# A change to a kernel

A Trainium2 kernel in raw Bass. Each change is traced through the code before it is run; then its result is given, and at the end why.

## The inputs

The reference program's inputs, by name, type and shape:

~~~text
L0_attn_x: float32 [8, 512, 128]
L0_attn_wq: float32 [1024, 128]
L0_attn_wk: float32 [1024, 128]
L0_attn_wv: float32 [1024, 128]
L0_attn_wo: float32 [128, 1024]
L0_ffn_ew: float32 [6, 3]
L0_ffn_act_w: float32 [6]
L0_ffn_We: float32 [20, 128, 128]
L0_ffn_be: float32 [20, 128]
L0_ffn_Wq: float32 [6, 128, 128]
L0_ffn_Wk: float32 [6, 128, 128]
L0_ffn_Wv: float32 [6, 128, 128]
L0_ffn_Wo: float32 [6, 128, 128]
L0_ffn_ln_g: float32 [128]
L0_ffn_ln_b: float32 [128]
~~~

## The kernel

This version passes the check below. Parts that the changes do not touch are left out, as marked.

~~~python
from contextlib import ExitStack
import numpy as np
import concourse.bass as bass
import concourse.mybir as mybir
F32 = mybir.dt.float32
BF16 = mybir.dt.bfloat16
F32R = mybir.dt.float32r
ACT = mybir.ActivationFunctionType
ALU = mybir.AluOpType
AX = mybir.AxisListType
P = 128
B, S, D = 8, 512, 128
CH = S // P
# ... lines 14 to 66 left out
def fold_weights(nc, ew, act_w, We, be, Wq, Wk, Wv, Wo, folded):
# ... lines 68 to 70 left out
    with ExitStack() as ctx:
        def sb(name, shape, dt=F32):
            return ctx.enter_context(nc.sbuf_tensor(name, shape, dt))
        def sem(name):
            return ctx.enter_context(nc.semaphore(name))
# ... lines 76 to 82 left out
        ident = sb("f_ident", [P, P])
# ... lines 84 to 88 left out
        ps_t = [ctx.enter_context(nc.psum_tensor(f"f_pt{i}", [P, 512], F32)) for i in range(2)]
        ps_w = [ctx.enter_context(nc.psum_tensor(f"f_pw{i}", [P, 512], F32)) for i in range(2)]
        ps_b = ctx.enter_context(nc.psum_tensor("f_pb", [P, 512], F32))
# ... lines 92 to 111 left out
        BO = BIAS + 3 * CELLS
# ... lines 113 to 126 left out
        def _(pool):
            pool.memset(ident[:, :], 0.0).then_inc(ident_ready, 1)
            pool.wait_ge(ident_ready, 1)
            pool.affine_select(out=ident[:, :], in_=ident[:, :], compare_op=ALU.not_equal, fill=1.0, base=0,
                               pattern=[[-1, P]], channel_multiplier=1).then_inc(ident_ready, 1)
        @block.tensor
        def _(pe):
            pe.wait_ge(loaded, 16 * LOADS)
            pe.wait_ge(ident_ready, 2)
            pe.transpose(ps_b[:, 0:n_edges], be_rows[:, :], ident[0:n_edges, 0:n_edges]).then_inc(be_turned, 1)
            def weights(c):
                return w_qk[:, 0, c, :], w_qk[:, 1, c, :], w4[:, 2, c, :]
            for c in range(CELLS + 1):
                if c < CELLS:
                    if c >= 2:
                        pe.wait_ge(weT_ready, c - 1)
                    for n, e in enumerate(edges[c]):
                        mm = pe.transpose(ps_t[c % 2][:, n * P:(n + 1) * P], we[:, e, :], ident[:, :])
                    mm.then_inc(we_turned, 1)
                if c >= 1:
# ... lines 147 to 152 left out
                    for n in range(3):
                        mm = pe.matmul(ps_w[b % 2][:, n * P:(n + 1) * P], weT[:, b % 2, n, :], weights(b)[n],
                                       start=True, stop=True)
                    mm.then_inc(products, 1)
            pe.wait_ge(be_ready, 1)
            for c in range(CELLS):
                for n, e in enumerate(edges[c]):
                    at = BIAS + n * CELLS + c
                    mm = pe.matmul(ps_b[:, at:at + 1], weights(c)[n], be_cols[:, e:e + 1], start=True, stop=True)
            mm.then_inc(biases, 1)
            pe.wait_ge(bv_ready, 1)
            pe.wait_ge(qk_bias_ready, 2)
            for c in range(CELLS):
                mm = pe.matmul(ps_b[:, BO + c:BO + c + 1], w4[:, 3, c, :], bv[:, c:c + 1], start=True, stop=True)
            mm.then_inc(bo_product, 1)
        @block.scalar
        def _(act):
            act.wait_ge(loaded, 16 * LOADS)
            for n in range(2):
                for c in range(CELLS):
                    i = act.activation(w_qk[:, n, c, :].rearrange("p (a d h) -> p a d h", a=2, h=4),
                                       w4[:, n, c, :].rearrange("p (a h d) -> p a d h", a=2, h=4), ACT.Copy)
            i.then_inc(reordered, 1)
            for c in range(CELLS):
# ... lines 177 to 179 left out
                act.activation(weT[:, c % 2, :, :], ps_t[c % 2][:, 0:3 * P].rearrange("p (n k) -> p n k", n=3),
                               ACT.Copy).then_inc(weT_ready, 1)
        @block.vector
        def _(dve):
# ... lines 184 to 188 left out
            def scale(c, col, src, by, also=1.0):
                return dve.tensor_scalar(out[:, c, col:col + P], src, by, also, ALU.mult, ALU.mult)
            for c in range(CELLS):
# ... lines 192 to 194 left out
                i = dve.tensor_tensor(out=bq[:, c:c + 1], in0=be_cols[:, e:e + 1], in1=ew_t[:, 3 * c:3 * c + 1],
                                      op=ALU.mult)
# ... lines 197 to 206 left out
            dve.tensor_tensor(out=bv[:, :], in0=bias(2), in1=ew_of[:, 2, :], op=ALU.mult).then_inc(bv_ready, 1)
            dve.tensor_tensor(out=out[:, :, C_QK + 2 * P], in0=bias(1), in1=ew_of[:, 1, :],
                              op=ALU.mult).then_inc(qk_bias_ready, 1)
            dve.scalar_tensor_tensor(out=out[:, :, C_QK + 2 * P + 1], in0=bias(0), scalar=DH ** -0.5,
                                     in1=ew_of[:, 0, :], op0=ALU.mult, op1=ALU.mult).then_inc(qk_bias_ready, 1)
            dve.wait_ge(bo_product, 1)
            dve.tensor_tensor(out=bo[:, :], in0=ps_b[:, BO:BO + CELLS], in1=aw_t[:, :],
                              op=ALU.mult).then_inc(bo_scaled, 1)
# ... lines 215 to 218 left out
def ffn(nc, name, sems, x_in, x_out, ln_g, ln_b, folded, first_group, groups):
# ... lines 220 to 222 left out
    with ExitStack() as ctx:
        def sb(what, shape, dt=F32):
            return ctx.enter_context(nc.sbuf_tensor(f"{name}_{what}", shape, dt))
        def bank(what, dt=F32, n=512):
            return ctx.enter_context(nc.psum_tensor(f"{name}_{what}", [P, n], dt))
        def sem(what):
            return sems(f"ffn_{what}")
        def own_sem(what):
            return ctx.enter_context(nc.semaphore(f"{name}_{what}"))
        nodes = sb("nodes", [P, STREAMS * SLOTS, S])
        queries = [sb(f"queries{p}", [2 * HEAD_ROWS, H // 2, S]) for p in range(2)]
        keys = [sb(f"keys{p}", [2 * HEAD_ROWS, H // 2, S]) for p in range(2)]
        q_parts = [sb(f"q_parts{p}", [P, 2, S], F32R) for p in range(2)]
        k_parts = [sb(f"k_parts{p}", [P, 2, S], F32R) for p in range(2)]
        values = [sb(f"values{p}", [P, CH, H, 2 * DH]) for p in range(2)]
        v_source = [sb(f"v_source{p}", [P, S]) for p in range(2)]
        probs = [sb(f"probs{g}", [P, 4, CH, S]) for g in range(2)]
# ... lines 240 to 242 left out
        mixed = [sb(f"mixed{g}", [P, S]) for g in range(2)]
        inv_sum = sb("inv_sum", [P, 2, CH, 4])
        ctx_tok = sb("ctx_tok", [P, CH, H, DH])
        ctx_feat = sb("ctx_feat", [P, S])
# ... lines 247 to 249 left out
        ident = sb("ident", [P, P])
        zero = sb("zero", [P, S], BF16)
# ... lines 252 to 260 left out
        score_bank = [score_pair[i // 2][:, (i % 2) * S:(i % 2 + 1) * S] for i in range(CH)]
        shifted_bank = [bank(f"shifted{i}") for i in range(2)]
        mix_bank = bank("mix")
        work_bank = bank("work")
# ... lines 265 to 279 left out
        shifted_ready, exp_done = sem("shifted_ready"), sem("exp_done")
# ... lines 281 to 285 left out
        mix_turned, inv_done, ctx_done = sem("mix_turned"), sem("inv_done"), sem("ctx_done")
# ... lines 287 to 334 left out
        def max_events(j, pair):
            if j < 0:
                return max_events(j + H, pair) - MAX_EVENTS
            return 2 * j + j // 2 + (1, 3 if j % 2 else 2)[pair]
# ... lines 339 to 341 left out
        def _(pe):
            pe.wait_ge(consts_ready, 2)
            readers = []
            def claim_work():
                for r in readers:
                    wait(pe, *r)
            def to_work(*last_readers):
                readers[:] = last_readers
            def neg_turn(step, t, j):
# ... lines 351 to 354 left out
                claim_work()
                wait(pe, neg_split, st, tt, 4, u + 1)
                pe.transpose(work_bank[0:16, 0:P],
                             neg_parts[u % 2][:, :, :].rearrange("p n c -> p (n c)").bitcast(F32),
                             ident[:, :]).then_inc(neg_turned, 1)
                to_work((neg_copied, st, tt, 4, u + 1))
            def work(step, t, j, between):
                before, after = step.at(-2), step.at(2)
                tb, ta = (None if t is None else t - 2), (None if t is None else t + 2)
                if j == 0 and runs(t, 0):
                    claim_work()
                    wait(pe, v_source_ready, step, t, 1, 1)
                    wait(pe, wv_loaded[step.par], step, t, 16, 16, Step.half_count)
                    for c in range(CH):
                        mm = pe.matmul(work_bank[:, c * P:(c + 1) * P], v_source[step.par][:, c * P:(c + 1) * P],
                                       w_v[step.par][:, :], start=True, stop=True)
                    mm.then_inc(v_product, 1)
                    to_work((v_ready, step, t, 1, 1))
                if j in (1, 2) and runs(t, -2):
                    claim_work()
                    wait(pe, mixed_ready, before, tb, 2, j)
                    for c in range(CH):
                        mm = pe.transpose(work_bank[:, c * P:(c + 1) * P], mixed[j - 1][:, c * P:(c + 1) * P],
                                          ident[:, :])
                    mm.then_inc(mix_turned, 1)
                    to_work((ctx_done, before, tb, 2, j))
                if j == 3 and runs(t, -2):
                    claim_work()
                    for c in range(CH):
                        mm = pe.transpose(work_bank[:, c * P:(c + 1) * P],
                                          ctx_tok[:, c, :, :].rearrange("p h d -> p (h d)"), ident[:, :])
                    mm.then_inc(ctx_turned, 1)
                    to_work((ctx_ready, before, tb, 1, 1))
                if j == 4 and runs(t, -2):
                    claim_work()
                    wait(pe, wn_loaded[step.par], before, tb, 16, 16, Step.half_count)
                    wn = w_node[step.par]
                    pe.matmul(work_bank[:, :], wn[:, 0:P], nodes[:, before.node(q_slot), :], start=True, stop=False)
                    pe.matmul(work_bank[:, :], wn[:, P:2 * P], ctx_feat[:, :], start=False, stop=True)\
                        .then_inc(node_product, 1)
                    to_work((node_ready, before, tb, 1, 1))
                if j == 5 and runs(t, 2):
                    claim_work()
# ... lines 398 to 400 left out
                    pe.matmul(work_bank[:, :], w_qk[step.par][:, 0:P], nodes[:, after.node(k_slot), :],
                              start=True, stop=True).then_inc(k_product, 1)
                    to_work((k_hi, after, ta, 1, 1), (k_left, after, ta, 1, 1))
                if j == 6 and runs(t, 2):
                    claim_work()
                    wait(pe, node_ready, after, ta, 1, 1 - STREAMS)
                    pe.matmul(work_bank[:, :], w_qk[step.par][:, P:2 * P], nodes[:, after.node(q_slot), :],
                              start=True, stop=True).then_inc(q_product, 1)
                    to_work((q_hi, after, ta, 1, 1), (q_left, after, ta, 1, 1))
            def scores(step, t, j, i):
# ... lines 411 to 417 left out
                rows = slice(HEAD_ROWS * (j // 4), HEAD_ROWS * (j // 4) + SCORE_ROWS)
                mm = pe.matmul(score_bank[i], q[rows, j % 4, i * P:(i + 1) * P].bitcast(F32R),
                               k[rows, j % 4, :].bitcast(F32R), start=True, stop=True)
                if i % 2 or (j % 2 and i == 2):
                    mm.then_inc(scores_ready, 1)
            def shifted(step, t, j, i):
# ... lines 424 to 427 left out
                wait(pe, exp_done, st, tt, 32, 4 * h + i - 1)
# ... lines 429 to 432 left out
                rows = slice(HEAD_ROWS * (h // 4), HEAD_ROWS * (h // 4) + SHIFT_ROWS)
                pe.matmul(shifted_bank[i % 2][:, :], k[rows, h % 4, i * P:(i + 1) * P].bitcast(F32R),
                          q[rows, h % 4, :].bitcast(F32R), start=True, stop=True).then_inc(shifted_ready, 1)
            def mix(step, t, j):
# ... lines 437 to 443 left out
                wait(pe, exp_done, st, tt, 32, 16 * g + 12 + c + 1)
                for h in range(4):
                    mm = pe.matmul(mix_bank[32 * h:32 * h + 32, :], values[st.par][:, c, 4 * g + h, :],
                                   probs[g][:, h, c, :], start=(c == 0), stop=(c == CH - 1))
                mm.then_inc(mix_done, 1)
# ... lines 449 to 460 left out
            def inputs(group):
                for s in range(STREAMS):
                    pe.wait_ge(in_normed, half_norm(group * STREAMS + s))
                    for c in range(CH):
                        mm = pe.transpose(score_bank[s][:, c * P:(c + 1) * P], tokens[s][:, c, :], ident[:, :])
                    mm.then_inc(in_turned, 1)
# ... lines 467 to 476 left out
            for n in range(2 * STREAMS):
# ... lines 478 to 480 left out
                for c in range(CH):
                    cols = slice(c * P, (c + 1) * P)
                    src = tokens[s][:, c, :] if group == 0 else nodes[:, s * SLOTS + OUT_SLOT, cols]
                    mm = pe.transpose(score_bank[s][:, cols], src, ident[:, :])
                mm.then_inc(out_turned, 1)
        @block.scalar
        def _(act):
            def exp(step, t, j, i):
# ... lines 489 to 496 left out
                act.activation(probs[g][:, h % 4, i, :], shifted_bank[i % 2][:, :], ACT.Exp).then_inc(exp_done, 1)
            def mixed_out(step, t, j):
# ... lines 499 to 506 left out
                act.activation(mixed[g][:, :], mix_bank[:, :], ACT.Copy).then_inc(mixed_ready, 1)
            def neg_copy(step, t, j):
# ... lines 509 to 514 left out
                act.activation(neg_rows[u % 2][:, :], work_bank[0:16, 0:P], ACT.Copy).then_inc(neg_copied, 1)
            def work(step, t, j):
                before, after = step.at(-2), step.at(2)
                tb, ta = (None if t is None else t - 2), (None if t is None else t + 2)
                if j == 0 and runs(t, 0):
                    wait(act, v_product, step, t, 1, 1)
                    wait(act, mix_done, step, t, 8, -8)
                    act.activation(values[step.par][:, :, :, 0:DH],
                                   work_bank[:, :].rearrange("p (c h d) -> p c h d", c=CH, h=H),
                                   ACT.Copy).then_inc(v_ready, 1)
                if j == 3 and runs(t, -2):
                    wait(act, ctx_turned, before, tb, 1, 1)
                    wait(act, node_product, before, tb, 1, 0)
                    act.activation(ctx_feat[:, :], work_bank[:, :], ACT.Copy).then_inc(ctx_ready, 1)
                if j == 4 and runs(t, -2):
                    wait(act, node_product, before, tb, 1, 1)
                    act.activation(nodes[:, before.node(out_slot), :], work_bank[:, :], ACT.Identity,
                                   bias=w_node[step.par][:, 2 * P:2 * P + 1]).then_inc(node_ready, 1)
                for jj, product, parts, hi, col in ((5, k_product, k_parts, k_hi, 2 * P),
                                                    (6, q_product, q_parts, q_hi, 2 * P + 1)):
                    if j == jj and runs(t, 2):
# ... lines 536 to 538 left out
                        act.activation(parts[step.par][:, 0, :], work_bank[:, :], ACT.Identity,
# ... lines 540 to 556 left out
            def inputs(group):
                spreads(group * STREAMS, 0)
                for s in range(STREAMS):
                    act.wait_ge(in_turned, half_norm(group * STREAMS + s))
                    dst = nodes[:, s * SLOTS, :] if group == 0 else tokens[s][:, :, :].rearrange("p c n -> p (c n)")
                    act.activation(dst, score_bank[s], ACT.Copy).then_inc(in_ready, 1)
# ... lines 563 to 568 left out
        def _(dve):
            def maxima(step, t, j):
                if not runs(t, 0):
                    return
                for p in range(2):
# ... lines 574 to 578 left out
                    for n in range(parts):
                        dve.wait_ge(scores_ready, step.count(MAX_EVENTS, max_events(j, p) - (parts - 1 - n)))
                        width = 2 // parts
                        dve.tensor_reduce(neg_max[u % 2][:, col + n:col + n + width],
                                          score_pair[p][:, n * S:(n + width) * S].rearrange("p (c k) -> p c k", c=width),
                                          AX.X, ALU.max, negate=True).then_inc(max_done, 1)
            def work(step, t, j):
                before, after = step.at(-2), step.at(2)
                tb, ta = (None if t is None else t - 2), (None if t is None else t + 2)
                if j in (1, 2) and runs(t, -2):
                    g = j - 1
                    turned = work_bank[:, :].rearrange("p (c h n) -> p c h n", c=CH, h=4)
                    wait(dve, mix_turned, before, tb, 2, g + 1)
                    dve.reciprocal(inv_sum[:, g, :, :], turned[:, :, :, DH]).then_inc(inv_done, 1)
                    wait(dve, inv_done, before, tb, 2, g + 1)
                    wait(dve, ctx_turned, before, tb, 1, 0)
                    dve.tensor_tensor(out=ctx_tok[:, :, 4 * g:4 * g + 4, :], in0=turned[:, :, :, 0:DH],
                                      in1=inv_sum[:, g, :, :].unsqueeze(3).broadcast_to([P, CH, 4, DH]),
                                      op=ALU.mult).then_inc(ctx_done, 1)
                for jj, parts, hi, left, col in ((5, k_parts, k_hi, k_left, 2 * P),
                                                 (6, q_parts, q_hi, q_left, 2 * P + 1)):
                    if j == jj and runs(t, 2):
                        wait(dve, hi, after, ta, 1, 1)
                        dve.scalar_tensor_tensor(out=parts[step.par][:, 1, :], in0=work_bank[:, :],
# ... lines 603 to 623 left out
            def inputs(group):
# ... lines 625 to 628 left out
                for s in range(STREAMS):
                    n = group * STREAMS + s
                    dve.wait_ge(spread_done, norm(n))
                    dve.reciprocal(inv_spread[:, s, :], spread[:, s, :]).then_inc(inv_spread_done, 1)
                    dve.wait_ge(inv_spread_done, norm(n))
                    for c in range(CH):
                        i = dve.tensor_scalar(tokens[s][:, c, :], tokens[s][:, c, :], moments[:, s, c, 0:1],
                                              inv_spread[:, s, c:c + 1], ALU.subtract, ALU.mult)
                    i.then_inc(in_normed, 1)
            def second_inputs():
# ... lines 639 to 642 left out
                dve.tensor_scalar(gain[:, :], gain[:, :], 0.5, None, ALU.mult)
                dve.tensor_scalar(offset[:, :], offset[:, :], 0.5, None, ALU.mult).then_inc(halves_ready, 1)
# ... lines 645 to 647 left out
            for group in range(2):
# ... lines 649 to 652 left out
                for s in range(STREAMS):
                    n = group * STREAMS + s
                    dve.wait_ge(spread_done, norm(2 * STREAMS + n))
                    dve.reciprocal(inv_spread[:, s, :], spread[:, s, :]).then_inc(inv_spread_done, 1)
                    if group == 1:
                        dve.wait_ge(out_summed, half_norm(s))
                    for c in range(CH):
                        i = dve.scalar_tensor_tensor(out=tokens[s][:, c, :],
                                                     in0=score_bank[s][:, c * P:(c + 1) * P],
                                                     scalar=moments[:, s, c, 0:1], in1=gain[:, :],
                                                     op0=ALU.subtract, op1=ALU.mult)
# ... lines 664 to 668 left out
                    for c in range(CH):
                        cols = slice(c * P, (c + 1) * P)
                        i = dve.scalar_tensor_tensor(out=res[:, cols], in0=tokens[s][:, c, :],
                                                     scalar=inv_spread[:, s, c:c + 1], in1=res[:, cols],
                                                     op0=ALU.mult, op1=ALU.add)
                    i.then_inc(out_summed, 1)
        @block.gpsimd
        def _(pool):
# ... lines 677 to 715 left out
            pool.memset(ident[:, :], 0.0).then_inc(ident_zeroed, 1)
            pool.wait_ge(ident_zeroed, 1)
            pool.affine_select(out=ident[:, :], in_=ident[:, :], compare_op=ALU.not_equal, fill=1.0, base=0,
# ... lines 719 to 721 left out
            for n in range(2 * STREAMS):
# ... lines 723 to 727 left out
                pool.tensor_tensor(out=res, in0=res, in1=offset[:, :].unsqueeze(1).broadcast_to([P, CH, P]),
                                   op=ALU.add).then_inc(res_offset, 1)
        @block.sync
        def _(sp):
# ... lines 732 to 743 left out
            def place_qk(step, t, j):
# ... lines 745 to 748 left out
                par, rows = nxt.par, slice(HEAD_ROWS * half, HEAD_ROWS * (half + 1))
# ... lines 750 to 797 left out
AH, AD = 16, 64
PAIRS = AH // 2
ROPE_THETA = 10000.0
TILES = AH * AD // P
MASKED = -1e30
SCORE_LOADS = (((0, 0), (2, P)), ((1, 0),), ((3, 0),))
P_AT = (0, P, 3 * P, 6 * P)
TURN_LOADS = (((0, 0),), ((1, 0), (3, 3 * P)), ((2, 0),))
TURN_WIDTH = (S, S, 2 * P)
PT_AT = {0: 0, 1: S, 3: S + 3 * P, 2: 2 * S}
P_COLS = 10 * P
def rope_tables():
    inv = (1.0 / np.float32(ROPE_THETA) ** (np.arange(0, AD, 2, dtype=np.float32) / np.float32(AD))).astype(np.float32)
    angle = np.outer(inv, np.arange(S, dtype=np.float32)).astype(np.float32)
    cos, sin = np.cos(angle).astype(np.float32), np.sin(angle).astype(np.float32)
    return np.concatenate([cos] * 4), np.concatenate([-sin, sin] * 2)
def attention(nc, x_in, x_out, wq, wk, wv, wo, cos, sin, batches):
    with ExitStack() as ctx:
        def sb(what, shape, dt=F32):
            return ctx.enter_context(nc.sbuf_tensor(f"a_{what}", shape, dt))
        def bank(what):
            return ctx.enter_context(nc.psum_tensor(f"a_{what}", [P, 512], F32))
        def sem(what):
            return ctx.enter_context(nc.semaphore(f"a_{what}"))
        raw_w = [sb(f"raw_w{n}", [P, TILES, P]) for n in range(4)]
        w_q, w_k, w_v, w_o = turned_w = [sb(f"w_{n}", [P, TILES, P]) for n in "qkvo"]
        cos_k, sin_k, cos_q, sin_q = (sb(n, [P, S]) for n in ("cos_k", "sin_k", "cos_q", "sin_q"))
        ident = sb("ident", [P, P])
        ident_h = sb("ident_h", [P, P], BF16)
        causal = sb("causal", [P, P], BF16)
        eps = sb("eps", [P, 1])
        zero = sb("zero", [P, S], BF16)
        tokens = sb("tokens", [P, batches, CH, P])
        stats = sb("stats", [P, batches, CH, 6])
        moments = sb("moments", [P, batches, CH, 2])
        spread = sb("spread", [P, batches, CH])
        inv_spread = sb("inv_spread", [P, batches, CH])
        x_all = sb("x_all", [P, batches, S])
        x_now = sb("x_now", [P, S])
        q_raw, k_raw, q_swap, k_swap, q_cos, k_cos = (
            sb(n, [P, S]) for n in ("q_raw", "k_raw", "q_swap", "k_swap", "q_cos", "k_cos"))
        q_rot = [[sb(f"q_rot{p}{a}", [P, S]) for a in range(2)] for p in range(2)]
        k_rot = [sb(f"k_rot{p}", [P, S]) for p in range(2)]
# ... lines 841 to 847 stand in the diff
        result = sb("result", [P, CH, P])
        score_bank = [bank(f"score{i}") for i in range(3)]
        turn_bank = [bank(f"turn{i}") for i in range(2)]
        ctx_bank, out_bank, work_bank = bank("ctx"), bank("out"), bank("work")
        loaded, consts = sem("loaded"), sem("consts")
        zeros_ready, tables_ready = sem("zeros_ready"), sem("tables_ready")
        ident_zeroed, causal_zeroed = sem("ident_zeroed"), sem("causal_zeroed")
        w_turned, w_ready = sem("w_turned"), sem("w_ready")
        tok_loaded = [sem(f"tok_loaded{half}") for half in range(2)]
        stats_done, moments_done, spread_done = sem("stats_done"), sem("moments_done"), sem("spread_done")
        inv_spread_done, normed, turned_in, x_all_ready = (
            sem("inv_spread_done"), sem("normed"), sem("turned_in"), sem("x_all_ready"))
        x_now_ready = sem("x_now_ready")
        product, work_out = sem("product"), sem("work_out")
# ... lines 862 to 868 stand in the diff
        block = ctx.enter_context(nc.Block())
        LOADS = 6
        CONSTS = 3
        def pair(b, n, per=1, extra=0):
            return b * (PAIRS * per) + (n * per + extra)
        def head(b, n, a, per=1, extra=0):
            return b * (2 * PAIRS * per) + ((2 * n + a) * per + extra)
        def first_batch(b):
            return isinstance(b, int) and b == 0
        def stages(engine, stage):
            stage(0, 0, before=False)
            with engine.Fori(0, batches - 1) as b:
                for n in range(1, PAIRS + 1):
                    stage(b, n)
            for n in range(1, PAIRS - 1):
                stage(batches - 1, n)
            stage(batches - 1, PAIRS - 1, ahead=False)
            stage(batches - 1, PAIRS, this=False, ahead=False)
        halves = (slice(0, batches // 2), slice(batches // 2, batches))
        @block.sync
        def _(sp):
            x_src = x_in.rearrange("b (c p) d -> p b c d", p=P)
            x_dst = x_out.rearrange("b (c p) d -> p b c d", p=P)
            for half, part in enumerate(halves):
                sp.dma_start(tokens[:, part, :, :].rearrange("p b c d -> p (b c) d"),
                             x_in[part, :, :].rearrange("b (c p) d -> p (b c) d", p=P)).then_inc(tok_loaded[half], 16)
            for n, w in enumerate((wq, wk, wv)):
                sp.dma_start(raw_w[n][:, :, :], w.rearrange("(t p) d -> p t d", p=P)).then_inc(loaded, 16)
            sp.dma_start(raw_w[3][:, :, :], wo.rearrange("d (t p) -> d t p", p=P)).then_inc(loaded, 16)
            sp.dma_start(cos_k[:, :], cos).then_inc(loaded, 16)
            sp.dma_start(sin_k[:, :], sin).then_inc(loaded, 16)
            def swap(job_pair, in_loop):
                for which, (dst, src) in enumerate(((q_swap, q_raw), (k_swap, k_raw))):
                    wait_apart(sp, (loaded, 16 * LOADS), work_out, job_pair(3, which + 1))
                    if in_loop:
                        wait_apart(sp, (loaded, 16 * LOADS), q_ready if which == 0 else k_ready, job_pair(1, 0))
# ... lines 905 to 908 left out
            def stage(b, n, this=True, ahead=True, before=True):
                if ahead:
                    swap(lambda per, extra: pair(b, n + 1, per, extra), True)
                if n == PAIRS:
                    wait_apart(sp, (loaded, 16 * LOADS), summed, b + 2)
                    sp.dma_start(x_dst[:, b, :, :], result[:, :, :]).then_inc(stored, 16)
                    wait_apart(sp, (loaded, 16 * LOADS), stored, b * 16 + 16)
                    if this:
# ... lines 917 to 919 left out
        def _(pool):
            pool.memset(zero[:, :], 0.0)
            pool.memset(ident[:, :], 0.0).then_inc(ident_zeroed, 1)
            pool.wait_ge(ident_zeroed, 1)
            pool.affine_select(out=ident[:, :], in_=ident[:, :], compare_op=ALU.not_equal, fill=1.0, base=0,
                               pattern=[[-1, P]], channel_multiplier=1).then_inc(ident_zeroed, 1)
            pool.wait_ge(ident_zeroed, 2)
            pool.tensor_copy(ident_h[:, :], ident[:, :]).then_inc(consts, 1)
# ... lines 928 to 931 left out
            def sin_parts(job_pair):
                for which, (tile, table) in enumerate(((q_swap, sin_q), (k_swap, sin_k))):
                    pool.wait_ge(swapped[which], job_pair(64, 64))
                    pool.tensor_tensor(out=tile[:, :], in0=tile[:, :], in1=table[:, :], op=ALU.mult)\
# ... lines 936 to 946 left out
            def stage(b, n, this=True, ahead=True, before=True):
                if ahead:
                    if n == PAIRS - 1:
                        take_batch(b + 1, pair(b, PAIRS, 3, 0))
                    sin_parts(lambda per, extra: pair(b, n + 1, per, extra))
            stages(pool, stage)
        @block.tensor
        def _(pe):
            pe.wait_ge(consts, CONSTS)
            pe.wait_ge(loaded, 16 * LOADS)
            for w in range(4):
                for half in range(2):
# ... lines 959 to 961 left out
                    for t in range(4):
                        mm = pe.transpose(turn_bank[half][:, t * P:(t + 1) * P], raw_w[w][:, 4 * half + t, :],
                                          ident[:, :])
                    mm.then_inc(w_turned, 1)
            def inputs(part):
                for b in range(part.start, part.stop):
                    pe.wait_ge(normed, b + 1)
                    if b >= 3:
                        pe.wait_ge(x_all_ready, b - 2)
                    for c in range(CH):
                        mm = pe.transpose(score_bank[b % 3][:, c * P:(c + 1) * P], tokens[:, b, c, :], ident[:, :])
                    mm.then_inc(turned_in, 1)
            def claim_work(value):
                if value is not None:
                    pe.wait_ge(work_out, value)
            def project(w, n, free):
                claim_work(free)
                pe.matmul(work_bank[:, :], w[:, n, :], x_now[:, :], start=True, stop=True).then_inc(product, 1)
            def project_v(n, free):
                claim_work(free)
                for c in range(CH):
                    mm = pe.matmul(work_bank[:, c * P:(c + 1) * P], x_now[:, c * P:(c + 1) * P], w_v[:, n, :],
                                   start=True, stop=True)
                mm.then_inc(product, 1)
            def scores(b, n, a, banks):
                first = n == 0 and a == 0 and first_batch(b)
                par = n % 2
                if a == 0 and 0 in banks:
                    pe.wait_ge(q_ready, pair(b, n, 1, 1))
                    pe.wait_ge(k_ready, pair(b, n, 1, 1))
                for bank_n in banks:
                    load = SCORE_LOADS[bank_n]
                    if not first:
                        pe.wait_ge(exp_done, head(b, n, a, 3, bank_n + 1 - 3))
                    for i, col in load:
                        out = score_bank[bank_n][:, col:col + (i + 1) * P]
                        pe.matmul(out, q_rot[par][a][:, i * P:(i + 1) * P], k_rot[par][:, 0:(i + 1) * P],
                                  start=True, stop=True, skip_group_check=True)
                        mm = pe.matmul(out[:, i * P:(i + 1) * P], ident_h[:, :], causal[:, :],
                                       start=False, stop=True, skip_group_check=True)
                    mm.then_inc(scores_ready, 1)
            def turn(b, n, a, loads):
# ... lines 1004 to 1010 stand in the diff
                        pe.wait_ge(turn_out_act, head(b, n, a, 2, 0))
                    if x == 2:
                        pe.wait_ge(turn_out_dve, head(b, n, a, 1, 1))
                    for j, col in load:
                        for i in range(j, CH):
                            at = col + (i - j) * P
# ... lines 1017 to 1022 stand in the diff
                for j in range(CH):
                    for a in range(2):
                        mm = pe.matmul(ctx_bank[AD * a:AD * a + AD, j * P:], v_tok[n % 2][:, j, AD * a:AD * a + AD],
                                       probs_t[a][:, PT_AT[j]:PT_AT[j] + (CH - j) * P],
                                       start=(j == 0), stop=(j == CH - 1), skip_group_check=True)
                mm.then_inc(mixed, 1)
            def project_out(b, n):
                pe.wait_ge(ctx_out, pair(b, n, 1, 1))
                if n == 0:
                    pe.wait_ge(summed, b + 1)
                for c in range(CH):
                    mm = pe.matmul(out_bank[:, c * P:(c + 1) * P], ctx_t[:, c * P:(c + 1) * P], w_o[:, n, :],
                                   start=(n == 0 and c == 0), stop=(n == PAIRS - 1), skip_group_check=True)
                mm.then_inc(projected, 1)
            inputs(halves[0])
            pe.wait_ge(w_ready, 8)
            pe.wait_ge(x_now_ready, 1)
            project(w_q, 0, None)
            project(w_k, 0, 1)
            project_v(0, 2)
            inputs(halves[1])
            pe.wait_ge(x_all_ready, batches)
            pe.wait_ge(zeros_ready, 1)
            def stage(b, n, this=True, ahead=True, before=True):
                nxt = (n + 1) % PAIRS
                if ahead:
                    if n == PAIRS - 1:
                        pe.wait_ge(x_now_ready, b + 2)
                    project(w_q, nxt, pair(b, n + 1, 3, 0))
                if this:
                    scores(b, n, 0, (0, 1, 2))
                if ahead:
                    project(w_k, nxt, pair(b, n + 1, 3, 1))
                if before:
                    turn(b, n - 1, 1, (0, 1))
                if this:
                    scores(b, n, 1, (0, 1))
                if before:
                    turn(b, n - 1, 1, (2,))
# ... lines 1062 to 1071 stand in the diff
                if before:
                    project_out(b, n - 1)
            stages(pe, stage)
        @block.scalar
        def _(act):
            act.wait_ge(consts, CONSTS)
            for half, part in enumerate(halves):
                act.wait_ge(moments_done, half + 1)
                act.activation(spread[:, part, :], moments[:, part, :, 1], ACT.Sqrt, bias=eps[:, 0:1])\
                    .then_inc(spread_done, 1)
                for k in range(4 * half, 4 * half + 4):
                    act.wait_ge(w_turned, k + 1)
                    act.activation(turned_w[k // 2][:, k % 2 * 4:k % 2 * 4 + 4, :],
                                   turn_bank[k % 2][:, :].rearrange("p (t o) -> p t o", t=4), ACT.Copy)\
                        .then_inc(w_ready, 1)
            def inputs(part):
                for b in range(part.start, part.stop):
                    act.wait_ge(turned_in, b + 1)
                    act.activation(x_all[:, b, :], score_bank[b % 3][:, :], ACT.Copy).then_inc(x_all_ready, 1)
            def take(dst, job_pair, which, also=()):
                act.wait_ge(product, job_pair(3, which + 1))
                for s_, value in also:
                    act.wait_ge(s_, value)
                act.activation(dst, work_bank[:, :] if which < 2 else
                               work_bank[:, :].rearrange("p (c o) -> p c o", c=CH), ACT.Copy).then_inc(work_out, 1)
# ... lines 1097 to 1102 stand in the diff
                        last = act.activation(probs[a][:, P_AT[i]:P_AT[i] + (i + 1) * P],
                                              score_bank[bank_n][:, col:col + (i + 1) * P], ACT.Exp,
                                              bias=neg_max[a][:, i:i + 1], accum_out=sums[a][:, i:i + 1])
                    last.then_inc(exp_done, 1)
            def turn_out(b, n, a, x):
                act.wait_ge(turned, head(b, n, a, 3, x + 1))
                at = (0, S, 2 * S)[x]
                act.activation(probs_t[a][:, at:at + TURN_WIDTH[x]], turn_bank[(a + x) % 2][:, 0:TURN_WIDTH[x]],
                               ACT.Copy).then_inc(turn_out_act, 1)
            first = lambda per, extra: extra
            inputs(halves[0])
            take(q_raw[:, :], first, 0)
            take(k_raw[:, :], first, 1)
            take(v_tok[0][:, :, :], first, 2)
            inputs(halves[1])
            def stage(b, n, this=True, ahead=True, before=True):
                def job(per, extra):
                    return pair(b, n + 1, per, extra)
                if ahead:
                    take(q_raw[:, :], job, 0, ((swapped[0], job(64, 0)), (cos_done, job(2, -1))))
                if this:
                    exps(b, n, 0)
                if ahead:
                    take(k_raw[:, :], job, 1, ((swapped[1], job(64, 0)), (cos_done, job(2, 0))))
                if before:
                    turn_out(b, n - 1, 1, 1)
                    turn_out(b, n - 1, 1, 2)
# ... lines 1130 to 1137 stand in the diff
                    take(v_tok[(n + 1) % 2][:, :, :], job, 2)
                if this:
                    turn_out(b, n, 0, 2)
            stages(act, stage)
# ... lines 1142 to 1148 stand in the diff
                    for c in range(CH):
                        last = dve.bn_stats(stats[:, b, c, :], tokens[:, b, c, :])
                last.then_inc(stats_done, 1)
                dve.wait_ge(stats_done, half + 1)
                for b in range(part.start, part.stop):
                    for c in range(CH):
                        last = dve.bn_aggr(moments[:, b, c, :], stats[:, b, c, :])
                last.then_inc(moments_done, 1)
            for half, part in enumerate(halves):
                dve.wait_ge(spread_done, half + 1)
                dve.reciprocal(inv_spread[:, part, :], spread[:, part, :]).then_inc(inv_spread_done, 1)
                dve.wait_ge(inv_spread_done, half + 1)
                for b in range(part.start, part.stop):
                    for c in range(CH):
                        last = dve.tensor_scalar(tokens[:, b, c, :], tokens[:, b, c, :], moments[:, b, c, 0:1],
                                                 inv_spread[:, b, c:c + 1], ALU.subtract, ALU.mult)
                    last.then_inc(normed, 1)
            for p in range(2):
                for a in range(2):
                    i = dve.memset(q_rot[p][a][AD * (1 - a):AD * (1 - a) + AD, :], 0.0)
            i.then_inc(zeros_ready, 1)
            dve.wait_ge(loaded, 16 * LOADS)
            dve.tensor_scalar(cos_q[:, :], cos_k[:, :], AD ** -0.5, None, ALU.mult).then_inc(tables_ready, 1)
            dve.tensor_scalar(sin_q[:, :], sin_k[:, :], AD ** -0.5, None, ALU.mult).then_inc(tables_ready, 1)
            dve.wait_ge(tables_ready, 2)
            def cos_parts(job_pair):
                for which, (dst, src, table) in enumerate(((q_cos, q_raw, cos_q), (k_cos, k_raw, cos_k))):
                    dve.wait_ge(work_out, job_pair(3, which + 1))
                    dve.tensor_tensor(out=dst[:, :], in0=src[:, :], in1=table[:, :], op=ALU.mult)\
                        .then_inc(cos_done, 1)
            def rotate(par, job_pair):
                dve.wait_ge(cos_done, job_pair(2, 2))
                dve.wait_ge(sin_done, job_pair(2, 1))
                for a in range(2):
                    rows = slice(AD * a, AD * a + AD)
                    i = dve.tensor_tensor(out=q_rot[par][a][rows, :], in0=q_cos[rows, :], in1=q_swap[rows, :],
                                          op=ALU.add)
                i.then_inc(q_ready, 1)
                dve.wait_ge(sin_done, job_pair(2, 2))
                dve.tensor_tensor(out=k_rot[par][:, :], in0=k_cos[:, :], in1=k_swap[:, :], op=ALU.add)\
                    .then_inc(k_ready, 1)
            def maxima(b, n, a):
                for bank_n, load in enumerate(SCORE_LOADS):
                    dve.wait_ge(scores_ready, head(b, n, a, 3, bank_n + 1))
                    for i, col in load:
                        last = dve.tensor_reduce(neg_max[a][:, i:i + 1],
# ... lines 1195 to 1209 stand in the diff
            first = lambda per, extra: extra
            cos_parts(first)
            rotate(0, first)
            def stage(b, n, this=True, ahead=True, before=True):
                def job(per, extra):
                    return pair(b, n + 1, per, extra)
                if this:
                    maxima(b, n, 0)
# ... lines 1218 to 1234 stand in the diff
                    dve.tensor_tensor(out=result[:, :, :], in0=out_bank[:, :].rearrange("p (c d) -> p c d", c=CH),
                                      in1=result[:, :, :], op=ALU.add).then_inc(summed, 1)
            stages(dve, stage)
def macaron_kernel(nc, x, wq, wk, wv, wo, ew, act_w, We, be, Wq, Wk, Wv, Wo, ln_g, ln_b, cos, sin, out):
    folded = nc.dram_tensor("folded_weights", [CELLS, P, C_END], F32).ap()
    x1 = nc.dram_tensor("x_after_first_ffn", [B, S, D], F32).ap()
    x2 = nc.dram_tensor("x_after_attention", [B, S, D], F32).ap()
    stack = ExitStack()
    shared = {}
    def sems(name):
        if name not in shared:
            shared[name] = stack.enter_context(nc.semaphore(name))
        return shared[name]
    with stack:
        layers(nc, sems, x, wq, wk, wv, wo, ew, act_w, We, be, Wq, Wk, Wv, Wo, ln_g, ln_b, cos, sin, folded, x1, x2,
               out)
def layers(nc, sems, x, wq, wk, wv, wo, ew, act_w, We, be, Wq, Wk, Wv, Wo, ln_g, ln_b, cos, sin, folded, x1, x2, out):
    groups = B // STREAMS
    fold_weights(nc, ew, act_w, We, be, Wq, Wk, Wv, Wo, folded)
    ffn(nc, "ffn1", sems, x, x1, ln_g, ln_b, folded, 0, groups)
    attention(nc, x1, x2, wq, wk, wv, wo, cos, sin, B)
    ffn(nc, "ffn2", sems, x2, out, ln_g, ln_b, folded, groups, groups)
_INS = ["L0_attn_x", "L0_attn_wq", "L0_attn_wk", "L0_attn_wv", "L0_attn_wo", "L0_ffn_ew", "L0_ffn_act_w", "L0_ffn_We",
        "L0_ffn_be", "L0_ffn_Wq", "L0_ffn_Wk", "L0_ffn_Wv", "L0_ffn_Wo", "L0_ffn_ln_g", "L0_ffn_ln_b"]
def kernel(**inputs):
    import numpy as _np
    import concourse.bacc as _bacc
    from concourse import mybir as _mybir
    from concourse.bass_utils import run_bass_kernel_spmd as _run
    nc = _bacc.Bacc("TRN2", target_bir_lowering=False, num_devices=1)
    arrays, args = {}, []
    given = {name: _np.ascontiguousarray(inputs[name]) for name in _INS}
    given["rope_cos"], given["rope_sin"] = rope_tables()
    for name, a in given.items():
        arrays[f"in_{name}"] = a
        args.append(nc.dram_tensor(f"in_{name}", a.shape, _mybir.dt.from_np(a.dtype), kind="ExternalInput").ap())
    args.append(nc.dram_tensor("out_0", (B, S, D), F32, kind="ExternalOutput").ap())
# ... lines 1272 to 1274 left out
~~~

## The check

Each version is built for the chip and then run in the instruction-level simulator with its race detector on. The run must end, and the outputs must be finite and agree with the reference within bounds. A version can fail by a data race, a semaphore race, a deadlock, NaN or inf, wrong values, a read of memory that it has not written, or a refusal by the build. The simulator fills memory that was never written with NaN and refuses most reads of bytes that still belong to an earlier tile. The race detector takes semaphore waits and drains, with what follows from them, as order. Queue order serves between TensorE's matmuls and transposes, except in the row-tile case below; on another engine it does not order a compute instruction's write after an earlier compute instruction's read, whatever the distance. It also counts as data races, when nothing orders them, two engines on one PSUM bank and 32-partition quadrant, reads included; two matmuls from different row tiles of one tiling mode into one bank and quadrant; and two Pool instructions in which different Q7 cores both read or both write the same 16 partitions, the cores being counted from each operand's start partition. A wait on an engine's compute instruction covers its earlier compute instructions. Most reads of SBUF or PSUM bytes last written under another tensor's name are refused, padding included.

## Change 1, to the kernel above

~~~diff
--- before.py
+++ after.py
@@ -841,7 +841,8 @@
         v_tok = [sb(f"v_tok{p}", [P, CH, P]) for p in range(2)]
         neg_max = [sb(f"neg_max{a}", [P, CH]) for a in range(2)]
         sums = [sb(f"sums{a}", [P, CH]) for a in range(2)]
-        inv_sums = [sb(f"inv_sums{a}", [P, CH]) for a in range(2)]
+        inv_sums = [sb(f"inv_sums{p}", [P, 2, CH]) for p in range(2)]
+        inv_rows = sb("inv_rows", [P, S])
         probs = [sb(f"probs{a}", [P, P_COLS]) for a in range(2)]
         probs_t = [sb(f"probs_t{a}", [P, P_COLS]) for a in range(2)]
         ctx_t = sb("ctx_t", [P, S])
@@ -862,7 +863,7 @@
         swapped = [sem(n) for n in ("q_swapped", "k_swapped")]
         cos_done, sin_done, q_ready, k_ready = sem("cos_done"), sem("sin_done"), sem("q_ready"), sem("k_ready")
         scores_ready, max_done, exp_done = sem("scores_ready"), sem("max_done"), sem("exp_done")
-        inv_done, probs_ready = sem("inv_done"), sem("probs_ready")
+        inv_done, inv_turned, inv_out = sem("inv_done"), sem("inv_turned"), sem("inv_out")
         turned, turn_out_dve, turn_out_act = sem("turned"), sem("turn_out_dve"), sem("turn_out_act")
         mixed, ctx_out, projected = sem("mixed"), sem("ctx_out"), sem("projected")
         x_loaded, summed, stored = sem("x_loaded"), sem("summed"), sem("stored")
@@ -1004,7 +1005,7 @@
                 for x in loads:
                     load = TURN_LOADS[x]
                     if x == 0:
-                        pe.wait_ge(probs_ready, head(b, n, a, 1, 1))
+                        pe.wait_ge(exp_done, head(b, n, a, 3, 3))
                     if x == 0 and not (n == 0 and a == 0 and first_batch(b)):
                         pe.wait_ge(turn_out_act, head(b, n, a, 2, -1))
                     if x == 1 and not (n == 0 and a == 0 and first_batch(b)):
@@ -1017,6 +1018,15 @@
                             mm = pe.transpose(turn_bank[(a + x) % 2][:, at:at + P],
                                               probs[a][:, P_AT[i] + j * P:P_AT[i] + (j + 1) * P], ident[:, :])
                     mm.then_inc(turned, 1)
+            def turn_inverse(b, n, free):
+                claim_work(free)
+                pe.wait_ge(inv_done, head(b, n, 1, 1, 1))
+                for c in range(CH):
+                    for a in range(2):
+                        mm = pe.matmul(work_bank[AD * a:AD * a + AD, c * P:(c + 1) * P],
+                                       inv_sums[n % 2][:, a, c:c + 1].broadcast_to([P, AD]), ident[:, :],
+                                       start=True, stop=True)
+                mm.then_inc(inv_turned, 1)
             def mix(b, n):
                 pe.wait_ge(turn_out_dve, pair(b, n, 2, 2))
                 pe.wait_ge(turn_out_act, pair(b, n, 4, 4))
@@ -1062,10 +1072,13 @@
                 if this:
                     scores(b, n, 1, (2,))
                 if before:
+                    turn_inverse(b, n - 1, pair(b, n + 1, 3, 2) if ahead else pair(b, n + this, 3, 0))
                     mix(b, n - 1)
                 if this:
                     turn(b, n, 0, (0, 1))
                 if ahead:
+                    if before:
+                        pe.wait_ge(inv_out, pair(b, n, 1, 0))
                     project_v(nxt, pair(b, n + 1, 3, 2))
                 if this:
                     turn(b, n, 0, (2,))
@@ -1097,6 +1110,7 @@
             def exps(b, n, a):
                 if not (n == 0 and first_batch(b)):
                     act.wait_ge(turned, head(b, n, a, 3, -3))
+                    act.wait_ge(inv_done, head(b, n, a, 1, -1))
                 for bank_n, load in enumerate(SCORE_LOADS):
                     act.wait_ge(max_done, head(b, n, a, 3, bank_n + 1))
                     for i, col in load:
@@ -1130,8 +1144,8 @@
                 if this:
                     exps(b, n, 1)
                 if before:
-                    act.wait_ge(mixed, pair(b, n, 1, 0))
-                    act.activation(ctx_t[:, :], ctx_bank[:, :], ACT.Copy).then_inc(ctx_out, 1)
+                    act.wait_ge(inv_turned, pair(b, n, 1, 0))
+                    act.activation(inv_rows[:, :], work_bank[:, :], ACT.Copy).then_inc(inv_out, 1)
                 if this:
                     turn_out(b, n, 0, 1)
                 if ahead:
@@ -1142,7 +1156,7 @@
         @block.vector
         def _(dve):
             dve.memset(eps[:, :], LN_EPS_BLOCK).then_inc(consts, 1)
-            dve.memset(inv_sums[0][:, :], 0.0).then_inc(summed, 1)
+            dve.memset(inv_sums[0][:, :, :], 0.0).then_inc(summed, 1)
             for half, part in enumerate(halves):
                 dve.wait_ge(tok_loaded[half], 16)
                 for b in range(part.start, part.stop):
@@ -1195,15 +1209,14 @@
                                                  score_bank[bank_n][:, col:col + (i + 1) * P], AX.X,
                                                  ALU.max, negate=True)
                     last.then_inc(max_done, 1)
-            def normalise(b, n, a):
+            def invert(b, n, a):
                 dve.wait_ge(exp_done, head(b, n, a, 3, 3))
-                dve.reciprocal(inv_sums[a][:, :], sums[a][:, :]).then_inc(inv_done, 1)
-                dve.wait_ge(inv_done, head(b, n, a, 1, 1))
-                for i in range(CH):
-                    cols = slice(P_AT[i], P_AT[i] + (i + 1) * P)
-                    last = dve.tensor_scalar(probs[a][:, cols], probs[a][:, cols], inv_sums[a][:, i:i + 1], None,
-                                             ALU.mult)
-                last.then_inc(probs_ready, 1)
+                dve.reciprocal(inv_sums[n % 2][:, a, :], sums[a][:, :]).then_inc(inv_done, 1)
+            def normalise(b, n):
+                dve.wait_ge(inv_out, pair(b, n, 1, 1))
+                dve.wait_ge(mixed, pair(b, n, 1, 1))
+                dve.tensor_tensor(out=ctx_t[:, :], in0=ctx_bank[:, :], in1=inv_rows[:, :], op=ALU.mult)\
+                    .then_inc(ctx_out, 1)
             def turn_out(b, n, a):
                 dve.wait_ge(turned, head(b, n, a, 3, 1))
                 dve.tensor_copy(probs_t[a][:, 0:S], turn_bank[a % 2][:, :]).then_inc(turn_out_dve, 1)
@@ -1218,17 +1231,19 @@
                 if before:
                     turn_out(b, n - 1, 1)
                 if this:
-                    normalise(b, n, 0)
+                    invert(b, n, 0)
                 if ahead:
                     cos_parts(job)
                 if this:
                     maxima(b, n, 1)
+                if before:
+                    normalise(b, n - 1)
                 if this:
                     turn_out(b, n, 0)
                 if ahead:
                     rotate((n + 1) % 2, job)
                 if this:
-                    normalise(b, n, 1)
+                    invert(b, n, 1)
                 if n == PAIRS:
                     dve.wait_ge(projected, pair(b, PAIRS, 1, 0))
                     dve.wait_ge(x_loaded, b * 16 + 16)
~~~

### Trace

1. The hunks in order.
- `inv_sums` becomes `[P, 2, CH]` per pair parity; `inv_rows` `[P, S]` is new in SBUF.
- Semaphore `probs_ready` goes; `inv_turned` and `inv_out` come.
- `turn` at x == 0 waits for `exp_done` instead of `probs_ready`.
- New `turn_inverse`: 8 matmuls into `work_bank`.
- PE stage: `turn_inverse` precedes `mix`; an `inv_out` wait precedes `project_v`.
- ACT `exps` gains an `inv_done` wait.
- ACT copies `work_bank` to `inv_rows` instead of `ctx_bank` to `ctx_t`, and loses its `mixed` wait.
- The memset of `inv_sums[0]` takes three indices.
- DVE: `invert` replaces the scaling of `probs`; `normalise` multiplies `ctx_bank` by `inv_rows` into `ctx_t`.
- DVE stage: `normalise(b, n - 1)` stands after `maxima(b, n, 1)`.

2. Values. Stationary `inv_sums[n % 2][:, a, c:c + 1].broadcast_to([P, AD])` is [128, 64], moving `ident` is [128, 128]. With `lhsT.T @ rhs` each output row m is the sum over k of inv[k]·ident[k, t] = inv[t]. Rows AD·a..AD·a+63, columns c·128.. thus hold 1/sum for head a, query chunk c. `mix` writes rows AD·a, columns = queries, from `ctx_bank[AD * a:AD * a + AD, j * P:]`. `sums[a][:, i:i + 1]` is query chunk i, so c matches i. Dividing after the sum over keys equals dividing before it. The exponentials have their maximum subtracted, so they lie in 0..1 and each sum is at least about 1; no 0·inf arises in the product with `ident`.

3. Legality. The output is 64 partitions at 0 or 64 and 128 columns, inside one bank; `mix` already has that column placement. The stationary operand reads SBUF with a repeated element along the free axis; dim 0 still steps one row. The Trainium skill limits the column step for fast weight load, which excludes FP32, and step 0 lies inside the range anyway. `normalise` has one PSUM input and one SBUF input, fp32. Every matmul has start and stop set, all eight cover disjoint column and quadrant areas, and nothing accumulates, so cleared `has_written` bits cost nothing (the Trainium skill's PSUM page: bits, not data, are cleared). All 128×512 elements are written before the ACT copy.

4. `work_bank` ownership: can the inverse overwrite k, or v overwrite the inverse? Let the global pair be N. At a stage with ahead, `claim_work` waits for `work_out` ≥ 3(N+1)+2, the take of k. For b=0, n=1 that is 8: job 0 gives 3, job 1 gives 4, 5, 6, job 2 gives q=7, k=8. `inv_turned` becomes 1 and ACT waits for `pair(0, 1, 1, 0)` = 1. PE then waits for `inv_out` ≥ 1 before `project_v`. The next q claims `pair(b, n + 1, 3, 0)` = 9, the take of v. At n=8 the inverse count needed is 8b+8, and eight per batch have been issued. Closed for ahead stages.

5. The tail, batches−1 = 7. Stage (7, 7, ahead=False): free = pair(7, 8, 3, 0) = 192, all 64 jobs. Stage (7, 8, this=False): again 192, which does not cover ACT's reading of the stage-7 inverse. Does anything? PE also waits for `inv_done` ≥ head(7, 7, 1, 1, 1) = 128. That increment is `invert(7, 7, 1)`, issued on DVE after `normalise(7, 6)`, whose `wait_ge(inv_out, pair(b, n, 1, 1))` is 63. So the ACT read has finished. Closed.

6. `inv_rows` reuse. ACT writes it at stage n+1 after `inv_turned` for pair n, which follows PE's wait on `inv_done` of `invert(n, 1)`. DVE issued that after `normalise(n - 1)`, the previous reader, and the wait covers earlier DVE instructions. Closed.

7. `inv_sums[n % 2]`: `invert(n, 0)` overwrites what `turn_inverse(n - 2)` read in stage n−1. Before it, DVE `turn_out(n - 1, 1)` waits for a `turned` increment issued by PE in stage n, after that read. PE matmuls complete in program order, which the Trainium skill's TensorE page states. `sums[a]`: `exps(n, a)` waits for `inv_done` ≥ 2n+a−1, and `invert(n-1, a)` is increment 2(n−1)+a+1, the same number. The startup memset is covered by DVE's later wait on its own `stats_done`.

8. `ctx_bank` and `ctx_t`. `normalise(n-1)` waits for `mixed` ≥ N with N the current pair, the count after `mix(n-1)`. `project_out(n-2)`, the reader of `ctx_t`, stands before that mix on PE. `mix(n-1)` writes a bank last read by `normalise(n-2)`; PE waited for its `ctx_out` in `project_out(n-2)`. Both directions close, and no bank overlap remains.

9. The old ACT wait on `mixed` also shielded `probs_t` and `v_tok`. ACT `turn_out(n, 0, 1)` waits for `turned` from a transpose that PE issues after `mix(n-1)`; DVE `turn_out(n, 0)` likewise. `take(v_tok[(n + 1) % 2]...)` waits for the product of `project_v`, also after that mix. `turn_out(n-1, 1, ...)` follows transposes issued after `mix(n-2)`. Closed.

10. The old DVE block had a wait on its own `inv_done`, which covered earlier DVE reads. Does `cos_parts` now overwrite `q_cos` and `k_cos` with `rotate` still reading? `rotate` for pair N increments `q_ready` and `k_ready`; PE `scores(N, 0)` waits for both; DVE `maxima(N, 0)` waits for `scores_ready`, before `cos_parts` for N+1. Closed. `neg_max[a]`: `invert` keeps the `exp_done` wait for its ACT reader. `probs[a]` is now written only by ACT, after `turned` ≥ 3(2n+a)−3, all three turns of the previous same-a head. The new `exp_done` value, head·3+3, covers all three banks.

11. Deadlock. In stage n, DVE `maxima(n, 1)` precedes `normalise(n-1)`; ACT runs `exps(n, 1)`, then the inverse copy. PE issues `scores(n, 1, (2,))` before `turn_inverse`, so the maxima can finish. The inverse needs `inv_done` = 2N, issued by DVE at the end of the previous stage. `mix` needs DVE `turn_out(n-1, 1)` and ACT `turn_out(n-1, 1, 2)`, both before the new copy. `project_v` needs only that copy, whose inputs are already issued. PE `turn(n, 0, (2,))` needs DVE `turn_out(n, 0)`, after `normalise(n-1)`, whose `mixed` and `inv_out` are both earlier. `project_out` needs `ctx_out`, available then. Final stage: DVE `normalise(7, 7)` comes before the wait on `projected` = 64. No cycle.

12. Semaphores: `inv_turned` is incremented by PE only, `inv_out` by ACT only, `inv_done` by DVE only, so each threshold names one increment. SBUF grows by 2048 + 32 bytes, small. The unseen lines around `take_batch` cannot be checked, but `product` and `work_out` counts are unaltered.

13. Weighing: no fault was found. The riskiest access is the last `turn_inverse` writing `work_bank` without an `inv_out` wait; `pe.wait_ge(inv_done, head(b, n, 1, 1, 1))` closes it through DVE's `inv_out` wait. A small doubt stays on the builder's handling of the broadcast stationary operand. The forecast is that the version passes.

Verdict before the run: it passes the check (chance of passing: 88 in 100).

### Result

The version passed the check. It also gave the right result on a Trainium2 chip.

## Why change 1 passed

A near version deadlocked:

~~~text
DeadlockException: Deadlock detected!
simulate(): machine quiescent with 6 timeline(s) still parked — deadlock:
  The program has branches, so an instruction said to be still to come may never run.
  Core 0: PE is stuck at I-12084 (EventSemaphore, just before kernel.py:1026): a_work_out (Sem201) is 192 and must be >= 195. Everything found on this core that adds to it has run; ACT I-12945 (Activation, kernel.py:1108) is the last in program order.
[cut]
~~~

From that version to this one:

~~~diff
--- before.py
+++ after.py
@@ -1073,5 +1073,5 @@
                     scores(b, n, 1, (2,))
                 if before:
-                    turn_inverse(b, n - 1, pair(b, n + 1, 3, 2) if ahead else pair(b, n, 3, 3))
+                    turn_inverse(b, n - 1, pair(b, n + 1, 3, 2) if ahead else pair(b, n + this, 3, 0))
                     mix(b, n - 1)
                 if this:
~~~

The easiest place to break was the `free` value that `turn_inverse` passes to `claim_work` in the two tail stages, where no further q, k or v projections are issued. `work_out` rises three times per pair: 8 batches × 8 pairs × 3 = 192.

The passing line gives `pair(b, n + this, 3, 0)` when `ahead` is false. Stage (7, 7) has `this` true and gives 7·24 + 8·3 = 192. Stage (7, 8) has `this` false and again gives 192. Both values are reachable, and both cover the last v take.

The near version used `pair(b, n, 3, 3)`. At n = 7 that is 168 + 21 + 3 = 192, which is right. At n = 8 it is 168 + 24 + 3 = 195, which asks for a job that does not exist. Its message says this directly: PE waits for `a_work_out` at 192 to reach 195, and everything found that adds to it has run. The rule that a wait may not exceed the increments issued comes from the code's counts and the message.

At (7, 8) the value 192 does not cover ACT's copy of the previous inverse out of `work_bank`. The wait on `inv_done` ≥ 128 does: DVE issues that `invert` after `normalise(7, 6)`, which waits for `inv_out` ≥ 63.

The trace in hindsight. The forecast was right. Step 5 decided it: it evaluated both tail stages, got 192 in each against "all 64 jobs", and found that `inv_done` ≥ 128 leads to DVE's wait for `inv_out` ≥ 63. Step 11 then searched for a cycle without returning to the `work_out` claim, so the near version's fault is excluded only by the count in step 5. The passing result settles the doubt that step 13 left open about the broadcast stationary operand, in the build and, by the chip run, on trn2. Step 12 left the lines around `take_batch` unread; the pass shows no fault there.

To carry over. When a new user of a shared bank waits on an existing counter, evaluate its threshold in every peeled tail stage and compare it with the total of increments. Where the threshold does not cover the new reader, find the wait that does.
